# Transformer block: latent attention with rotary parts, then routed gated expert FFN

A Trainium2 kernel in raw Bass, and a series of changes to it. Each change is traced through the code, then its result is given.

The kernel is written with one instruction stream per engine, and hand-placed semaphores order the streams. Attention runs first: projected queries and keys are split into bf16 parts, stacked through `parts_dram` into `qst` and `kst`, and multiplied into PSUM, with row maxima carried as extra rows. A router then selects tokens by sorting and by eight counting steps on the vector engine that use the tensor engine for sums. The FFN runs 64 tiles, 16 for each of four blocks: `up_gate` fills `bank` and `stp`, a mask matmul expands the routing weights, and `down` accumulates into `obank`. The first 48 tiles have their gate product made early by the scalar engine and gpsimd; the rest are made by the vector engine.

## The inputs

The reference program's inputs, by name, type and shape:

~~~text
L0_attn_x: float32 [4, 512, 128]
L0_attn_Wd_q_w: float32 [128, 64]
L0_attn_Wd_q_b: float32 [64]
L0_attn_Wu_q_w: float32 [64, 128]
L0_attn_Wu_q_b: float32 [128]
L0_attn_Wq_r_w: float32 [64, 128]
L0_attn_Wq_r_b: float32 [128]
L0_attn_Wk_r_w: float32 [128, 128]
L0_attn_Wk_r_b: float32 [128]
L0_attn_Wd_kv_w: float32 [128, 64]
L0_attn_Wd_kv_b: float32 [64]
L0_attn_Wu_k_w: float32 [64, 128]
L0_attn_Wu_k_b: float32 [128]
L0_attn_Wu_v_w: float32 [64, 128]
L0_attn_Wu_v_b: float32 [128]
L0_attn_Wo_w: float32 [128, 128]
L0_attn_Wo_b: float32 [128]
L0_ffn_Wr: float32 [128, 64]
L0_ffn_br: float32 [64]
L0_ffn_Wup: float32 [64, 128, 32]
L0_ffn_bup: float32 [64, 32]
L0_ffn_Wgate: float32 [64, 128, 32]
L0_ffn_bgate: float32 [64, 32]
L0_ffn_Wdown: float32 [64, 32, 128]
L0_ffn_bdown: float32 [64, 128]
~~~

## The kernel

This version passes the check below. Parts that the changes do not touch are left out, as marked.

~~~python
from contextlib import ExitStack
import concourse.bass as bass
from concourse import mybir
F32 = mybir.dt.float32
BF16 = mybir.dt.bfloat16
I32 = mybir.dt.int32
ALU = mybir.AluOpType
ACT = mybir.ActivationFunctionType
AX = mybir.AxisListType.X
P = 128
B, S, D = 4, 512, 128
NT = S // P
H, HD = 16, 8
LAT = 64
E, HE = 64, 32
GRP, TOPK = 64, 16
TOK = B * S
BUDGET = TOK // GRP * TOPK
HALF = TOK // 2
NB = HALF // GRP
RUN = S // 2
NE = E * HE // P
EPT = P // HE
SCALE = 1.0 / float(H + LAT + LAT) ** 0.5
EPS = 1e-5
QROWS = 48
MROWS = 2
KST = QROWS + MROWS
NPRE, NPOST = 9, 7
NQ = 4
UQ = 2 * NT
NQUAD = B * NQ
ST_LAG = 28
PV_LAG = 5
PT = 8
SORT = [(m, d) for m in (2 ** k for k in range(1, 11)) for d in [0] + [m >> j for j in range(2, 11) if m >> j]]
STAGES_RUN = sum(m <= 256 for m, _ in SORT)
STAGES_PAIR = sum(m <= 512 for m, _ in SORT)
SLOTS = 16 * NQUAD + ST_LAG + 2 * PV_LAG + 2
EARLY = 3 * NE
DIGITS = 8
WD, WKR, WKRS, WR, WO = 0, 128, 256, 384, 448
WUQ, WQR, WQRS = 0, 128, 256
WUK, WUV = 0, 128
CBD, CCQ, CAQ, CBQ, CCK, CAK, CBK, CUP, CGT = 0, 1, 2, 3, 4, 5, 6, 7, 23
KID, KCOS, KSIN = 0, 128, 640
KTRI, KBLK, KH01, KPAIR, KOTHER, KNEXT, KONE = 0, 128, 256, 384, 512, 640, 768
KEND = 896
def pre_base(b):
    return b * NPRE + max(b - 2, 0) * NPOST
def post_base(b):
    return min(b + 3, B) * NPRE + b * NPOST
def pre_slot(b, k):
    return 64 * (b - 1) + 8 + 3 * k if b else k - NPRE
POST_AT = [34, 37, 40, 43, 51, 54, 61]
def post_slot(b, k):
    return 64 * (b + 1) + POST_AT[k]
def nat_use(n):
    return n + max(0, (n + 12) // 16 - 1)
def mt_use(g):
    return min(16 * (g + 1) + 4, 16 * NQUAD) + g
def build(nc, x, wa, wb, cols, rows, wup, wgate, wdown, bdown, trig, cst, selc, kdig, out):
    ctx = ExitStack()
    with ctx:
        def sb(name, shape, dt=F32):
            return ctx.enter_context(nc.sbuf_tensor(name, shape, dt))
        def sem(name):
            return ctx.enter_context(nc.semaphore(name))
        parts_dram = nc.dram_tensor("parts_dram", (B, 2, 2, 3 * 8, 8 * S), BF16, kind="Internal").ap()
# ... lines 70 to 72 left out
        rows_s = sb("rows_s", [P, 320])
        wup_s = sb("wup_s", [P, NE * P])
        wgate_s = sb("wgate_s", [P, NE * P])
        wdown_s = sb("wdown_s", [P, NE, P])
        bdown_s = sb("bdown_s", [E, P])
        cst_s = sb("cst_s", [P, KEND])
        selc_s = sb("selc_s", [P, 8 * P])
        sel_s = sb("sel_s", [96, 8 * P], BF16)
        kdig_s = sb("kdig_s", [P, DIGITS, 16], I32)
        trig_s = sb("trig_s", [P, 1152])
        ident = trig_s[:, KID:KID + P]
# ... lines 84 to 139 left out
        def tiles(flat, first, count):
            return [flat[:, S * k:S * k + S] for k in range(first, first + count)]
# ... lines 142 to 151 left out
        bank = [ctx.enter_context(nc.psum_tensor(f"bank{i}", [P, 512], F32)) for i in range(2)]
        stp = ctx.enter_context(nc.psum_tensor("stp", [P, 2, 2, S], F32))
        obank = ctx.enter_context(nc.psum_tensor("obank", [P, S], F32))
        misc = ctx.enter_context(nc.psum_tensor("misc", [P, 512], F32))
# ... lines 156 to 165 left out
        parts_ready = sem("parts_ready")
        parts_stored = [sem(f"parts_stored{b}") for b in range(B)]
        stacks_ready = [sem(f"stacks_ready{i}") for i in range(2)]
        nat_filled = sem("nat_filled")
        nat_free = sem("nat_free")
        mparts_ready = sem("mparts_ready")
        mrows_ready = [sem(f"mrows_ready{i}") for i in range(2)]
        st_filled = sem("st_filled")
        exp_done = sem("exp_done")
        pv_done = sem("pv_done")
# ... lines 176 to 184 left out
        rmat_out = sem("rmat_out")
        fsp_ready = sem("fsp_ready")
        fs_ready = sem("fs_ready")
        gate_out = sem("gate_out")
        early_done = sem("early_done")
        den_done = sem("den_done")
        up_filled = sem("up_filled")
        gate_filled = sem("gate_filled")
        mask_filled = sem("mask_filled")
        silu_done = sem("silu_done")
        u_done = sem("u_done")
        h_done = sem("h_done")
        down_done = sem("down_done")
        yT_ready = sem("yT_ready")
        yt_filled = sem("yt_filled")
        y_ready = sem("y_ready")
        stored = [sem("stored0"), sem("stored1")]
        dve_step = sem("dve_step")
        pool_step = sem("pool_step")
        block = ctx.enter_context(nc.Block())
        def h2(q, g1):
            return 4 * (q // 2) + 2 * g1 + q % 2
        @block.sync
        def _(sp):
            sp.dma_start(xin[:, 0], x[0].rearrange("(p i) d -> p i d", i=NT)).then_inc(loaded_x[0], 16)
            for dst, src in ((trig_s[:, KCOS:], trig[:, KCOS:]), (rows_s[:, :], rows[0].partition_broadcast(P))):
                sp.dma_start(dst, src).then_inc(loaded_w, 16)
            for b in range(1, B):
                sp.dma_start(xin[:, b], x[b].rearrange("(p i) d -> p i d", i=NT)).then_inc(loaded_x[b], 16)
            for dst, src in ((wup_s[:, :], wup), (wgate_s[:, :], wgate),
                             (wdown_s[:, :, :], wdown.rearrange("p (n d) -> p n d", n=NE)),
                             (bdown_s[:, :], bdown), (selc_s[0:96, :], selc), (cst_s[:, :], cst),
                             (kdig_s[:, :, :], kdig.rearrange("p (s k) -> p s k", k=16))):
                sp.dma_start(dst, src).then_inc(loaded_ffn, 16)
            def stack(b):
                for a in range(2):
                    sp.wait_ge(parts_ready, 2 * b + a + 1)
                    for hp in range(2):
                        sp.dma_start(parts_dram[b, a, hp].rearrange("(c d) (h t) -> (d h) c t", c=3, h=8),
                                     parts[64 * hp:64 * hp + 64, a]).then_inc(parts_stored[b], 16)
                sp.wait_ge(parts_stored[b], 64)
                if b >= 2:
                    sp.wait_ge(st_filled, 32 * (b - 1))
                for hp in range(2):
                    for r0, reps in ((0, 3), (24, 2), (40, 1)):
                        src = parts_dram[b, 0, hp, 0:8 * reps]
                        r = 64 * hp + r0
                        sp.dma_start(qst[r:r + 8 * reps, b % 2], src.rearrange("r (h t) -> r h t", h=8))\
                          .then_inc(stacks_ready[b % 2], 16)
                    for c in range(6):
                        part = (0, 0, 0, 1, 1, 2)[c]
                        src = parts_dram[b, 1, hp, 8 * part:8 * part + 8]
                        r = 64 * hp + 8 * c
                        sp.dma_start(kst[r:r + 8, b % 2], src.rearrange("r (h t) -> r h t", h=8))\
                          .then_inc(stacks_ready[b % 2], 16)
            def mrows(g):
                b, q = divmod(g, NQ)
                sp.wait_ge(nat_free, mt_use(g) + 1)
                for p in range(MROWS):
                    for hp in range(2):
                        a = h2(q, 0)
                        r, m = 64 * hp + QROWS + p, 4 * p + 2 * hp
                        sp.dma_start(qst[r:r + 1, b % 2, a:a + 3:2, :], mts[m:m + 2, g % 2, :])\
                          .then_inc(mrows_ready[g % 2], 16)
            stack(0)
            for b in range(B):
                for q in range(NQ):
                    if q == 2 and b + 1 < B:
                        stack(b + 1)
                    mrows(NQ * b + q)
            sp.wait_ge(swap_in, 1)
            for k in range(2):
                sp.dma_start(other[64 * k:64 * k + 64, :], ping[0][64 - 64 * k:128 - 64 * k, :]).then_inc(swapped, 16)
            sp.wait_ge(fsp_ready, 3)
            for half in range(2):
                tok = msf.rearrange("e (b h t) -> e b h t", b=B, h=2)[:, :, half]
                sp.dma_start(tok, ping[0][64 * half:64 * half + 64, :].rearrange("e (b t) -> e b t", b=B))\
                  .then_inc(fs_ready, 16)
                for part in range(3):
                    for eg in range(2):
                        r = 64 * half + 32 * eg
                        tok = fs[32 * part:32 * part + 32, eg].rearrange("e (b h t) -> e b h t", b=B, h=2)[:, :, half]
                        sp.dma_start(tok, fsp[r:r + 32, part].rearrange("e (b t) -> e b t", b=B)).then_inc(fs_ready, 16)
            for blk in range(B):
                sp.wait_ge(y_ready, blk + 1)
                sp.dma_start(out[blk].rearrange("(p i) d -> p i d", i=NT), y_s[:, blk % 2])\
                  .then_inc(stored[blk % 2], 16)
            for k in range(2):
                sp.wait_ge(stored[k], 16 * B // 2)
        @block.gpsimd
        def _(pool):
            steps = [0]
            def link(ins):
                steps[0] += 1
                ins.then_inc(pool_step, 1)
                pool.wait_ge(pool_step, steps[0])
            def rsqrt(k):
                pool.wait_ge(var_ready, k + 1)
                pool.tensor_tensor(rstd[:, :], vare[:, :], half_neg[:, :], ALU.pow).then_inc(rstd_ready, 1)
# ... lines 284 to 286 left out
            steps[0] += 1
            pool.memset(kst[:, :, :, :], 1.0).then_inc(vzero, 1)
            pool.wait_ge(pool_step, steps[0])
            v = vaug[:, :, :, :, :].rearrange("p a k (f j) c -> p (a k f) j c", j=2)
            for j in range(2):
                pool.memset(v[:, :, j, 16 * j + 8:16 * j + 9], 1.0).then_inc(vzero, 1)
            pool.wait_ge(loaded_w, 96)
            pool.tensor_copy(identb[:, :], ident).then_inc(consts_ready, 1)
            def split(b):
                for a in range(2):
                    pool.wait_ge(misc_free, pre_base(b) + 5 + 3 * a)
                    link(pool.tensor_tensor(rope[:, a, 2], rope[:, a, 2], rope[:, a, 1], ALU.add))
                    if b:
                        pool.wait_ge(parts_stored[b - 1], 64)
                    link(pool.tensor_copy(parts[:, a, 0], rope[:, a, 2]))
                    link(pool.tensor_tensor(rope[:, a, 1], rope[:, a, 2], parts[:, a, 0], ALU.subtract))
                    link(pool.tensor_copy(parts[:, a, 1], rope[:, a, 1]))
                    pool.tensor_tensor(parts[:, a, 2], rope[:, a, 1], parts[:, a, 1], ALU.subtract)\
                        .then_inc(parts_ready, 1)
            def residual(b):
                pool.wait_ge(loaded_x[b], 16)
                if b:
                    pool.wait_ge(misc_free, post_base(b - 1) + 4)
                pool.tensor_tensor(xbo[:, :, :], xin[:, b],
                                   rows_s[:, 128:256].unsqueeze(1).broadcast_to([P, NT, P]), ALU.add)\
                    .then_inc(xbo_ready, 1)
# ... lines 313 to 326 left out
            pool.wait_ge(loaded_ffn, 112)
            pool.tensor_copy(sel_s[:, :], selc_s[0:96, :]).then_inc(consts_ready, 1)
            pool.wait_ge(pv_done, NT * NQUAD)
            pool.wait_ge(parts_stored[B - 1], 64)
            pool.wait_ge(misc_free, post_base(B - 1) + NPOST)
            for t in range(EARLY):
                pool.wait_ge(silu_done, t + 1)
                pool.wait_ge(gate_out, t + 1)
                pool.tensor_tensor(early_u[t], act_s[:, t % 2], u_s[:, t % 2], ALU.mult).then_inc(early_done, 1)
        @block.scalar
        def _(act):
# ... lines 338 to 364 left out
            def router_exp(b):
                act.wait_ge(logits_ready, b + 1)
                nc.scalar.activation(sc[:, :, :], sc[:, :, :], ACT.Exp).then_inc(rexp_ready, 1)
            def ffn_out(blk):
                act.wait_ge(down_done, NE * (blk + 1))
                if blk:
                    act.wait_ge(yt_filled, blk)
                nc.scalar.activation(yT, obank[:, :], ACT.Copy).then_inc(yT_ready, 1)
            for dst, src in ((trig_s[:, 0:KCOS], trig[:, 0:KCOS]), (wa_s[:, :], wa), (cols_s[:, :], cols), (wb_s[:, :], wb)):
                act.dma_start(dst, src).then_inc(loaded_w, 16)
            act.wait_ge(loaded_w, 96)
            for k in range(2):
                pre_task(0, k)
            for n in range(SLOTS + 64):
                u = (n - ST_LAG) // 2
                if (n - ST_LAG) % 2 == 0 and 0 <= u < UQ * NQUAD:
                    act.wait_ge(st_filled, u + 1)
                    if u >= PT:
                        act.wait_ge(pv_done, (u - PT) // 2 + 1)
                    nc.scalar.activation(pt[:, u % PT], stp[:, u % 2], ACT.Exp, scale=SCALE)\
                        .then_inc(exp_done, 1)
                if (n - ST_LAG) % 2 == 0 and u % UQ == 2 and (u // UQ) % 2 == 0 and 0 < u // UQ <= NQUAD:
# ... lines 387 to 389 left out
                    if g >= NQ:
                        act.wait_ge(misc_filled, post_base(g // NQ - 1) + s + 1)
                    nc.scalar.activation(osb[:, s], obank[:, :], ACT.Copy).then_inc(o_out, 1)
                for b in range(1, B):
                    for k in range(2):
# ... lines 395 to 404 left out
            for t in range(B * NE):
                n = t % NE
                act.wait_ge(up_filled, t + 1)
                if t >= 2:
                    act.wait_ge(early_done, min(t - 1, EARLY))
                if t >= EARLY + 2:
                    act.wait_ge(u_done, t - 1 - EARLY)
                nc.scalar.activation(act_s[:, t % 2], bank[t % 2][:, :], ACT.Silu,
                                     bias=cols_s[:, CUP + n:CUP + n + 1]).then_inc(silu_done, 1)
                if t < EARLY:
                    act.wait_ge(gate_filled, t + 1)
                    nc.scalar.activation(u_s[:, t % 2], stp[:, 0, t % 2], ACT.Identity,
                                         bias=cols_s[:, CGT + n:CGT + n + 1]).then_inc(gate_out, 1)
                if t == EARLY - 1:
                    for blk in range(EARLY // NE - 1):
# ... lines 420 to 424 left out
        def _(pe):
            def tile_w(c):
                return wa_s[:, c:c + P]
# ... lines 428 to 477 left out
            def nat(n):
                g, i = divmod(n, 16)
                b, q = divmod(g, NQ)
                t, g1, hp = i // 4, i // 2 % 2, i % 2
                if i == 0 and q == 0:
                    pe.wait_ge(stacks_ready[b % 2], 16 * 18 * (b // 2 + 1))
                use = nat_use(n)
                if use >= 2:
                    pe.wait_ge(nat_free, use - 1)
                r, h = 64 * hp, h2(q, g1)
                nc.tensor.matmul(bank[use % 2][:, :], qst[r:r + QROWS, b % 2, h, P * t:P * t + P],
                                 kst[r:r + QROWS, b % 2, h, :], start=True, stop=True).then_inc(nat_filled, 1)
            def max_rows(g):
                use = mt_use(g)
                pe.wait_ge(nat_free, use - 1)
                pe.wait_ge(mparts_ready, g + 1)
                o = bank[use % 2][0:4 * MROWS, 0:S // 2].bitcast(BF16)
                for t in range(NT):
                    last = nc.tensor.transpose(o[:, P * t:P * t + P],
                                               mpart[:, g % 2, t].rearrange("p a b -> p (a b)"), identb[:, :])
                last.then_inc(nat_filled, 1)
            def scores(u):
# ... lines 500 to 507 left out
                for hp in range(2):
                    r = 64 * hp
                    last = nc.tensor.matmul(stp[:, u % 2, hp], kst[r:r + KST, b % 2, h, P * kt:P * kt + P],
                                            qst[r:r + KST, b % 2, h, :], start=True, stop=True)
                last.then_inc(st_filled, 1)
            def weigh(v):
                g, kt = divmod(v, NT)
# ... lines 515 to 521 left out
                for hp in range(2):
                    for g1 in range(2):
                        c = 32 * (2 * hp + g1)
                        last = nc.tensor.matmul(obank[c:c + 32, :], vaug[:, b % 2, kt, 8 * hp + h2(q, g1)],
                                                pt[:, (2 * v + g1) % PT, hp], start=(j == 0 and kt == 0),
                                                stop=(j == 1 and kt == NT - 1), tile_position=(0, c))
                last.then_inc(pv_done, 1)
            pe.wait_ge(loaded_w, 96)
            pe.wait_ge(consts_ready, 1)
            for k in range(NPRE):
                pre_task(0, k)
            pe.wait_ge(vzero, 3)
            for n in range(SLOTS + 64):
                if n < 16 * NQUAD:
                    nat(n)
                if n >= 16 and n % 16 == 3 and n // 16 <= NQUAD:
                    max_rows(n // 16 - 1)
                if (n - ST_LAG) % 2 == 0 and n >= ST_LAG:
                    u = (n - ST_LAG) // 2
                    if u < UQ * NQUAD:
                        scores(u)
                    if u >= PV_LAG and (u - PV_LAG) % 4 == 0 and u - PV_LAG < UQ * NQUAD:
                        weigh((u - PV_LAG) // 2)
                        weigh((u - PV_LAG) // 2 + 1)
# ... lines 546 to 552 left out
                            post_task(b, k)
            pe.wait_ge(loaded_ffn, 112)
            def up_gate(t):
                blk, n = divmod(t, NE)
                xb = x2T[:, S * blk:S * blk + S]
                if t >= 2:
                    pe.wait_ge(silu_done, t - 1)
                nc.tensor.matmul(bank[t % 2][:, :], wup_s[:, P * n:P * n + P], xb, start=True, stop=True)\
                    .then_inc(up_filled, 1)
                if t >= 2:
                    pe.wait_ge(gate_out, min(t - 1, EARLY))
                if t >= EARLY + 2:
                    pe.wait_ge(u_done, t - 1 - EARLY)
                nc.tensor.matmul(stp[:, 0, t % 2], wgate_s[:, P * n:P * n + P], xb, start=True, stop=True)\
                    .then_inc(gate_filled, 1)
            for t in range(EARLY):
                up_gate(t)
            def summed(k, jobs):
                pe.wait_ge(rmat_in, k + 1)
                for c, w, mat, rhs in jobs:
                    last = nc.tensor.matmul(misc[:, c:c + w], cst_s[:, mat:mat + P], rhs, start=True, stop=True)
                last.then_inc(rmat_out, 1)
            for s in range(DIGITS):
                summed(s, [(0, 16, KONE, cnt[:, :])])
            summed(DIGITS, [(0, 1, KONE, one[:, 0:1]), (1, NB, KTRI, eq[:, :]), (17, NB, KBLK, eq[:, :]),
                            (33, 1, KH01, one[:, 1:2])])
            pe.wait_ge(rmat_in, DIGITS + 2)
            nc.tensor.transpose(misc[0:1, 0:P], one[:, 4:5], ident).then_inc(rmat_out, 1)
            pe.wait_ge(rmat_in, DIGITS + 3)
            nc.tensor.transpose(misc[:, P:P + 1], trow[0:1, P:2 * P], ident[0:1, 0:1]).then_inc(rmat_out, 1)
            summed(DIGITS + 3, [(0, 2, KPAIR, one[:, 6:8]), (2, B, KOTHER, eqc[:, :]), (2 + B, B, KNEXT, eqc[:, :])])
            pe.wait_ge(fsp_ready, 3)
            for k in range(B * NT):
                b, i = divmod(k, NT)
                for half in range(2):
                    r = 64 * half
                    last = nc.tensor.matmul(misc[r:r + 64, k:k + 1], ping[0][:, RUN * b + i:RUN * b + RUN:NT],
                                            cst_s[:, KBLK + r:KBLK + r + 1], start=True, stop=True)
            last.then_inc(den_done, 1)
            pe.wait_ge(loaded_ffn, 112)
            pe.wait_ge(consts_ready, 2)
            pe.wait_ge(fs_ready, 16 * 14)
            def down(t):
                blk, n = divmod(t, NE)
                pe.wait_ge(h_done, t + 1)
                if n == 0:
                    if blk:
                        pe.wait_ge(yT_ready, blk)
                    nc.tensor.matmul(obank[:, :], bdown_s[:, :], msf[:, S * blk:S * blk + S], start=True, stop=False)
                nc.tensor.matmul(obank[:, :], wdown_s[:, n], h_s[:, t % 3], start=False, stop=n == NE - 1)\
                    .then_inc(down_done, 1)
            def back(blk):
                pe.wait_ge(yT_ready, blk + 1)
                pe.wait_ge(y_ready, blk + 0) if blk else pe.wait_ge(den_done, 1)
                for i in range(NT):
                    last = nc.tensor.transpose(misc[:, P * i:P * i + P], vaug_f[:, 7, i::NT], ident)
                last.then_inc(yt_filled, 1)
            for t in range(B * NE):
                blk, n = divmod(t, NE)
                if t >= EARLY:
                    up_gate(t)
                if t >= 2:
                    pe.wait_ge(h_done, t - 1)
                nc.tensor.matmul(stp[:, 1, t % 2], sel_s[:, P * (n % 8):P * (n % 8) + P],
                                 fs[:, n // 8, S * blk:S * blk + S], start=True, stop=True).then_inc(mask_filled, 1)
                if t >= 2:
                    down(t - 2)
                if n == 5 and blk:
                    back(blk - 1)
            down(B * NE - 2)
            down(B * NE - 1)
            back(B - 1)
        @block.vector
        def _(dve):
            steps = [0]
            V = nc.vector
            def link(ins):
                steps[0] += 1
                ins.then_inc(dve_step, 1)
                dve.wait_ge(dve_step, steps[0])
            def norm_stats(src):
                for i in range(NT):
                    last = V.bn_stats(stats[:, i], src[:, i])
                link(last)
                for i in range(NT):
                    last = V.bn_aggr(mv[:, i], stats[:, i])
                link(last)
                V.tensor_scalar(vare[:, :], mv[:, :, 1], EPS, None, ALU.add).then_inc(var_ready, 1)
            def norm_apply(src, k):
                dve.wait_ge(rstd_ready, k + 1)
                for i in range(NT):
                    last = V.tensor_scalar(xn[:, i], src[:, i], mv[:, i, 0:1], rstd[:, i:i + 1],
                                           ALU.subtract, ALU.mult)
                return last
            first_norm, second_norm = (0, 1, 2, 4), (3, 5, 6, 7)
            def pre_stats(b):
                dve.wait_ge(loaded_x[b], 16)
                norm_stats(xin[:, b])
            def pre_norm(b):
                norm_apply(xin[:, b], first_norm[b]).then_inc(xn_ready, 1)
            def pre_task(b, k):
                dve.wait_ge(misc_filled, pre_base(b) + k + 1)
                if k in (2, 3, 5, 6):
                    a, c = divmod(k - 2, 3)
                    if b:
                        dve.wait_ge(parts_ready, 2 * (b - 1) + a + 1)
                    col = ((CAQ, CBQ), (CAK, CBK))[a][c]
                    V.scalar_tensor_tensor(out=rope[:, a, c], in0=misc[:, :], scalar=cols_s[:, col:col + 1],
                                           in1=(cosT, sinT)[c], op0=ALU.add, op1=ALU.mult).then_inc(misc_free, 1)
                elif k in (4, 7):
                    a = (k - 4) // 3
# ... lines 664 to 667 left out
                elif k == 8:
                    dve.wait_ge(vzero, 3)
                    if b >= 2:
                        dve.wait_ge(pv_done, NT * NQ * (b - 1))
# ... lines 672 to 681 left out
            def post_task(b, k):
                if k in (0, 1, 3, 5):
                    dve.wait_ge(misc_filled, post_base(b) + k + 1)
                if k in (0, 1):
                    m = misc[:, :].rearrange("p (r c) -> p r c", c=16)
                    link(V.reciprocal(rden[:, k], m[:, :, 8]))
                    V.tensor_tensor(ot[:, :, 64 * k:64 * k + 64].rearrange("p i (r d) -> p i r d", d=HD),
                                    misc[:, :].rearrange("p (i r c) -> p i r c", i=NT, c=16)[:, :, :, 0:HD],
                                    rden[:, k].rearrange("p (i r) -> p i r", i=NT)
                                    .unsqueeze(3).broadcast_to([P, NT, 8, HD]), ALU.mult).then_inc(misc_free, 1)
                elif k == 3:
                    dve.wait_ge(xbo_ready, b + 1)
# ... lines 694 to 705 left out
            def router_norm(b):
                dve.wait_ge(rexp_ready, b + 1)
                link(V.tensor_reduce(srow[:, 1], sc[:, :, :], AX, ALU.add))
                link(V.reciprocal(srow[:, 2], srow[:, 1]))
                V.tensor_tensor(sc[:, :, :], sc[:, :, :], srow[:, 2].unsqueeze(2).broadcast_to([P, NT, E]),
                                ALU.mult).then_inc(sc_ready, 1)
            def row_max(n):
                g, i = divmod(n, 16)
                t, c = i // 4, 2 * (i % 2) + i // 2 % 2
                use = nat_use(n)
                dve.wait_ge(nat_filled, use + 1)
                V.tensor_reduce(mx[:, g % 2, t, c:c + 1], bank[use % 2][:, :], AX, ALU.max).then_inc(nat_free, 1)
            def max_parts(g):
                dve.wait_ge(nat_free, nat_use(16 * g + 15) + 1)
                if g >= 2:
                    dve.wait_ge(nat_filled, mt_use(g - 2) + 1)
                m = mx[:, g % 2]
                link(V.tensor_scalar(mpart[:, g % 2, :, 0], m, -1.0, None, ALU.mult))
                V.scalar_tensor_tensor(out=mpart[:, g % 2, :, 1], in0=m, scalar=-1.0, in1=mpart[:, g % 2, :, 0],
                                       op0=ALU.mult, op1=ALU.subtract).then_inc(mparts_ready, 1)
            def max_rows(g):
                use = mt_use(g)
                dve.wait_ge(nat_filled, use + 1)
                if g >= 2:
                    dve.wait_ge(mrows_ready[g % 2], 32 * MROWS * (g // 2))
                V.tensor_copy(mts[:, g % 2, :], bank[use % 2][0:4 * MROWS, 0:S // 2].bitcast(BF16))\
                    .then_inc(nat_free, 1)
            def exchange(top_d, low_d, top_s, low_s):
                V.tensor_tensor(top_d, top_s, low_s, ALU.max)
                link(V.tensor_tensor(low_d, top_s, low_s, ALU.min))
# ... lines 736 to 748 left out
            def sort_b(b, ks):
                dve.wait_ge(misc_free, post_base(b) + NPOST)
                for k in ks:
                    sort_stage(k, RUN * b, RUN * b + RUN)
            def merge(b2, ks):
                for k in ks:
                    sort_stage(k, S * (b2 - 1), S * b2)
# ... lines 756 to 811 left out
            def ask():
                asks[0] += 1
                V.engine_nop().then_inc(rmat_in, 1)
                dve.wait_ge(rmat_out, asks[0])
            for s in range(DIGITS):
# ... lines 817 to 821 left out
                link(V.scalar_tensor_tensor(out=pick[:, :], in0=misc[:, 0:16], scalar=float(BUDGET),
                                            in1=cand[:, :].bitcast(F32), op0=ALU.is_ge, op1=ALU.mult))
                link(V.tensor_reduce(prefix[:, :].bitcast(F32), pick[:, :], AX, ALU.max))
            least = prefix[:, :].bitcast(F32)
# ... lines 826 to 828 left out
            link(V.tensor_copy(rt[:, 0:34], misc[:, 0:34]))
            V.tensor_scalar(one[:, 2:3], rt[:, 0:1], -1.0, float(BUDGET), ALU.mult, ALU.add)
            link(V.tensor_tensor_scan(gr[:, 0], rt[:, 17:33], rt[:, 17:33], 0.0, ALU.add, ALU.max))
            link(V.scalar_tensor_tensor(out=gr[:, 1], in0=gr[:, 0], scalar=rt[:, 33:34], in1=rt[:, 1:17],
                                        op0=ALU.add, op1=ALU.add))
            link(V.tensor_tensor(gr[:, 2], gr[:, 1], rt[:, 17:33], ALU.subtract))
            link(V.scalar_tensor_tensor(out=gr[:, 3], in0=gr[:, 2], scalar=one[:, 2:3], in1=eq[:, :],
                                        op0=ALU.is_lt, op1=ALU.mult))
            link(V.tensor_tensor(gr[:, 4], gr[:, 3], gt[:, :], ALU.add))
            V.tensor_reduce(one[:, 7:8], gr[:, 4], AX, ALU.add)
            link(V.tensor_scalar(gr[:, 5], gr[:, 4], -3.0, 3.0, ALU.mult, ALU.add))
            link(V.tensor_tensor(gr[:, 0], gr[:, 5], gmin[:, :], ALU.max))
            link(V.tensor_reduce(one[:, 4:5], gr[:, 0], AX, ALU.min))
# ... lines 842 to 847 left out
            link(V.tensor_copy(one[:, 5:6], misc[:, P:P + 1]))
            V.tensor_scalar(ping[0][:, :], scT[:, :], one[:, 5:6], None, ALU.is_gt, ALU.add, accum_out=one[:, 6:7])
            link(V.tensor_scalar(ping[1][:, :], scT[:, :], one[:, 5:6], None, ALU.is_equal))
            link(V.tensor_reduce(eqc[:, :], ping[1][:, :].rearrange("p (b t) -> p b t", b=B), AX, ALU.add))
            ask()
            link(V.tensor_copy(rt[:, 0:2 + 2 * B], misc[:, 0:2 + 2 * B]))
            link(V.scalar_tensor_tensor(out=one[:, 9:10], in0=rt[:, 1:2], scalar=float(GRP), in1=rt[:, 0:1],
                                        op0=ALU.mult, op1=ALU.subtract))
            link(V.tensor_tensor_scan(eqo[:, 0], rt[:, 2:2 + B], rt[:, 2:2 + B], 0.0, ALU.add, ALU.max))
            link(V.tensor_tensor(eqo[:, 1], eqo[:, 0], rt[:, 2 + B:2 + 2 * B], ALU.subtract))
            link(V.tensor_tensor_scan(other[:, :], ping[1][:, :], ping[1][:, :], 0.0, ALU.add, ALU.max))
            o_ = other[:, :].rearrange("p (b t) -> p b t", b=B)
            link(V.tensor_tensor(o_, o_, eqo[:, 1].unsqueeze(2).broadcast_to([P, B, RUN]), ALU.add))
            link(V.scalar_tensor_tensor(out=other[:, :], in0=other[:, :], scalar=one[:, 9:10], in1=ping[1][:, :],
                                        op0=ALU.is_le, op1=ALU.mult))
            link(V.tensor_tensor(ping[0][:, :], ping[0][:, :], other[:, :], ALU.add))
            link(V.tensor_tensor(ping[0][:, :], ping[0][:, :], scT[:, :], ALU.mult))
            V.engine_nop().then_inc(fsp_ready, 1)
            link(V.tensor_copy(fsp[:, 0], ping[0][:, :]))
            link(V.tensor_tensor(ping[1][:, :], ping[0][:, :], fsp[:, 0], ALU.subtract))
            link(V.tensor_copy(fsp[:, 1], ping[1][:, :]))
            V.engine_nop().then_inc(fsp_ready, 1)
            V.tensor_tensor(fsp[:, 2], ping[1][:, :], fsp[:, 1], ALU.subtract).then_inc(fsp_ready, 1)
            dve.wait_ge(den_done, 1)
            link(V.tensor_scalar(rtok[:, :], misc[:, 0:NT * B], 1e-6, None, ALU.add))
            link(V.reciprocal(rtok[:, :], rtok[:, :]))
            def finish(blk):
                dve.wait_ge(yt_filled, blk + 1)
                if blk >= 2:
                    dve.wait_ge(stored[blk % 2], 16 * (blk // 2))
                for i in range(NT):
                    k = NT * blk + i
                    last = V.scalar_tensor_tensor(out=y_s[:, blk % 2, i], in0=misc[:, P * i:P * i + P],
                                                  scalar=rtok[:, k:k + 1], in1=x2[:, blk, i],
                                                  op0=ALU.mult, op1=ALU.add)
                last.then_inc(y_ready, 1)
            for t in range(B * NE):
                blk, n = divmod(t, NE)
                if t < EARLY:
                    u = early_u[t]
                    dve.wait_ge(early_done, t + 1)
                else:
                    u = u_s[:, t % 2]
                    dve.wait_ge(gate_filled, t + 1)
                    dve.wait_ge(silu_done, t + 1)
                    if t >= 2:
                        dve.wait_ge(h_done, t - 1)
                    V.scalar_tensor_tensor(out=u, in0=stp[:, 0, t % 2], scalar=cols_s[:, CGT + n:CGT + n + 1],
                                           in1=act_s[:, t % 2], op0=ALU.add, op1=ALU.mult).then_inc(u_done, 1)
                    dve.wait_ge(u_done, t + 1 - EARLY)
                dve.wait_ge(mask_filled, t + 1)
                if t >= 3:
                    dve.wait_ge(down_done, t - 2)
                V.tensor_tensor(h_s[:, t % 3], stp[:, 1, t % 2], u, ALU.mult).then_inc(h_done, 1)
                if n == 6 and blk:
                    finish(blk - 1)
            finish(B - 1)
    return nc
def kernel(**inputs):
    import numpy as np
    import concourse.bacc as bacc
    from concourse.bass_utils import run_bass_kernel_spmd as run
    f = {k: np.asarray(v) for k, v in inputs.items()}
    a = {k[8:]: v for k, v in f.items() if k.startswith("L0_attn_")}
    m = {k[7:]: v for k, v in f.items() if k.startswith("L0_ffn_")}
    order = np.arange(D).reshape(2, 8, HD).transpose(0, 2, 1).reshape(-1)
    swap = order ^ 1
    worder = np.arange(D).reshape(2, 2, 2, 2, HD).transpose(1, 0, 2, 3, 4).reshape(-1)
    wa = np.concatenate([a["Wd_q_w"], a["Wd_kv_w"], a["Wk_r_w"][:, order], a["Wk_r_w"][:, swap],
# ... lines 917 to 919 left out
    cols = np.concatenate([np.concatenate([a["Wd_q_b"], a["Wd_kv_b"]])[:, None],
                           a["Wu_q_b"][order][:, None], a["Wq_r_b"][order][:, None], a["Wq_r_b"][swap][:, None],
                           a["Wu_k_b"][order][:, None], a["Wk_r_b"][order][:, None], a["Wk_r_b"][swap][:, None],
                           m["bup"].reshape(NE, P).T, m["bgate"].reshape(NE, P).T], axis=1)
    rows = np.concatenate([a["Wu_v_b"], a["Wo_b"], m["br"]])[None]
    wup = m["Wup"].transpose(1, 0, 2).reshape(D, E * HE)
    wgate = m["Wgate"].transpose(1, 0, 2).reshape(D, E * HE)
    wdown = m["Wdown"].reshape(NE, P, D).transpose(1, 0, 2).reshape(P, NE * D)
    one = np.float32(1)
    ids = np.arange(D // 2, dtype=np.float32)
# ... lines 930 to 933 left out
    p = np.arange(P)
    half, ex = p // E, p % E
    same = half[:, None] == half[None, :]
    trig = np.concatenate([np.eye(P, dtype=np.float32), cos[order // 2], sin[order // 2] * sign], axis=1)
    cst = np.concatenate([
        (same & (ex[:, None] < ex[None, :])), same, (half[:, None] < half[None, :]),
        (ex[:, None] == ex[None, :]), (ex[:, None] == ex[None, :]) & ~same,
        (ex[:, None] == ex[None, :]) & (half[:, None] > half[None, :]),
        np.ones((P, P))], axis=1).astype(np.float32)
    selc = np.zeros((3, 32, 8, EPT, HE), np.float32)
# ... lines 944 to 954 left out
    args = [nc.dram_tensor(k, v.shape, mybir.dt.from_np(v.dtype), kind="ExternalInput").ap() for k, v in arrays.items()]
    out = nc.dram_tensor("out", (B, S, D), F32, kind="ExternalOutput").ap()
# ... lines 957 to 960 left out
~~~

## The check

Each version is built for the chip and then run in the instruction-level simulator with its race detector on. The run must end, and the outputs must be finite and agree with the reference within bounds. A version can fail by a data race (a PSUM bank conflict among them), a semaphore race, a deadlock, NaN or inf, wrong values, a read of memory that it has not written, or a refusal by the build. The simulator fills memory that was never written with NaN and refuses most reads of bytes that still belong to an earlier tile.

## Change 1, to the kernel above

~~~diff
--- before.py
+++ after.py
@@ -38,6 +38,8 @@
 STAGES_PAIR = sum(m <= 512 for m, _ in SORT)
 SLOTS = 16 * NQUAD + ST_LAG + 2 * PV_LAG + 2
 EARLY = 3 * NE
+EARLY_FIRST, EARLY_DIGIT, EARLY_COUNT = 34, 1, 2
+DIRECT = 8
 DIGITS = 8
 WD, WKR, WKRS, WR, WO = 0, 128, 256, 384, 448
 WUQ, WQR, WQRS = 0, 128, 256
@@ -255,12 +257,15 @@
             sp.wait_ge(swap_in, 1)
             for k in range(2):
                 sp.dma_start(other[64 * k:64 * k + 64, :], ping[0][64 - 64 * k:128 - 64 * k, :]).then_inc(swapped, 16)
-            sp.wait_ge(fsp_ready, 3)
+            sp.wait_ge(fsp_ready, 1)
             for half in range(2):
                 tok = msf.rearrange("e (b h t) -> e b h t", b=B, h=2)[:, :, half]
                 sp.dma_start(tok, ping[0][64 * half:64 * half + 64, :].rearrange("e (b t) -> e b t", b=B))\
                   .then_inc(fs_ready, 16)
-                for part in range(3):
+            for part in range(3):
+                if part:
+                    sp.wait_ge(fsp_ready, 1 + part)
+                for half in range(2):
                     for eg in range(2):
                         r = 64 * half + 32 * eg
                         tok = fs[32 * part:32 * part + 32, eg].rearrange("e (b h t) -> e b h t", b=B, h=2)[:, :, half]
@@ -565,7 +570,7 @@
                     pe.wait_ge(u_done, t - 1 - EARLY)
                 nc.tensor.matmul(stp[:, 0, t % 2], wgate_s[:, P * n:P * n + P], xb, start=True, stop=True)\
                     .then_inc(gate_filled, 1)
-            for t in range(EARLY):
+            for t in range(EARLY_FIRST):
                 up_gate(t)
             def summed(k, jobs):
                 pe.wait_ge(rmat_in, k + 1)
@@ -574,13 +579,20 @@
                 last.then_inc(rmat_out, 1)
             for s in range(DIGITS):
                 summed(s, [(0, 16, KONE, cnt[:, :])])
+                for k in range(EARLY_DIGIT):
+                    up_gate(EARLY_FIRST + s * EARLY_DIGIT + k)
+            done = EARLY_FIRST + DIGITS * EARLY_DIGIT
             summed(DIGITS, [(0, 1, KONE, one[:, 0:1]), (1, NB, KTRI, eq[:, :]), (17, NB, KBLK, eq[:, :]),
                             (33, 1, KH01, one[:, 1:2])])
             pe.wait_ge(rmat_in, DIGITS + 2)
             nc.tensor.transpose(misc[0:1, 0:P], one[:, 4:5], ident).then_inc(rmat_out, 1)
             pe.wait_ge(rmat_in, DIGITS + 3)
             nc.tensor.transpose(misc[:, P:P + 1], trow[0:1, P:2 * P], ident[0:1, 0:1]).then_inc(rmat_out, 1)
+            for k in range(EARLY_COUNT):
+                up_gate(done + k)
             summed(DIGITS + 3, [(0, 2, KPAIR, one[:, 6:8]), (2, B, KOTHER, eqc[:, :]), (2 + B, B, KNEXT, eqc[:, :])])
+            for t in range(done + EARLY_COUNT, EARLY):
+                up_gate(t)
             pe.wait_ge(fsp_ready, 3)
             for k in range(B * NT):
                 b, i = divmod(k, NT)
@@ -591,15 +603,31 @@
             last.then_inc(den_done, 1)
             pe.wait_ge(loaded_ffn, 112)
             pe.wait_ge(consts_ready, 2)
-            pe.wait_ge(fs_ready, 16 * 14)
+            def mask(t):
+                blk, n = divmod(t, NE)
+                if t >= 2:
+                    pe.wait_ge(h_done, t - 1)
+                if t == DIRECT:
+                    pe.wait_ge(fs_ready, 16 * 14)
+                if t < DIRECT:
+                    for half in range(2):
+                        r = 64 * half
+                        for part in range(3):
+                            last = nc.tensor.matmul(stp[:, 1 - half, t % 2, 0:RUN], sel_s[r:r + 32, P * n:P * n + P],
+                                                    fsp[r:r + 32, part, RUN * blk:RUN * blk + RUN],
+                                                    start=part == 0, stop=part == 2)
+                else:
+                    last = nc.tensor.matmul(stp[:, 1, t % 2], sel_s[:, P * (n % 8):P * (n % 8) + P],
+                                            fs[:, n // 8, S * blk:S * blk + S], start=True, stop=True)
+                last.then_inc(mask_filled, 1)
             def down(t):
                 blk, n = divmod(t, NE)
                 pe.wait_ge(h_done, t + 1)
-                if n == 0:
-                    if blk:
-                        pe.wait_ge(yT_ready, blk)
-                    nc.tensor.matmul(obank[:, :], bdown_s[:, :], msf[:, S * blk:S * blk + S], start=True, stop=False)
-                nc.tensor.matmul(obank[:, :], wdown_s[:, n], h_s[:, t % 3], start=False, stop=n == NE - 1)\
+                if n == 0 and blk:
+                    pe.wait_ge(yT_ready, blk)
+                if n == NE - 1:
+                    nc.tensor.matmul(obank[:, :], bdown_s[:, :], msf[:, S * blk:S * blk + S], start=False, stop=False)
+                nc.tensor.matmul(obank[:, :], wdown_s[:, n], h_s[:, t % 3], start=n == 0, stop=n == NE - 1)\
                     .then_inc(down_done, 1)
             def back(blk):
                 pe.wait_ge(yT_ready, blk + 1)
@@ -611,10 +639,7 @@
                 blk, n = divmod(t, NE)
                 if t >= EARLY:
                     up_gate(t)
-                if t >= 2:
-                    pe.wait_ge(h_done, t - 1)
-                nc.tensor.matmul(stp[:, 1, t % 2], sel_s[:, P * (n % 8):P * (n % 8) + P],
-                                 fs[:, n // 8, S * blk:S * blk + S], start=True, stop=True).then_inc(mask_filled, 1)
+                mask(t)
                 if t >= 2:
                     down(t - 2)
                 if n == 5 and blk:
@@ -862,8 +887,8 @@
                                         op0=ALU.is_le, op1=ALU.mult))
             link(V.tensor_tensor(ping[0][:, :], ping[0][:, :], other[:, :], ALU.add))
             link(V.tensor_tensor(ping[0][:, :], ping[0][:, :], scT[:, :], ALU.mult))
+            link(V.tensor_copy(fsp[:, 0], ping[0][:, :]))
             V.engine_nop().then_inc(fsp_ready, 1)
-            link(V.tensor_copy(fsp[:, 0], ping[0][:, :]))
             link(V.tensor_tensor(ping[1][:, :], ping[0][:, :], fsp[:, 0], ALU.subtract))
             link(V.tensor_copy(fsp[:, 1], ping[1][:, :]))
             V.engine_nop().then_inc(fsp_ready, 1)
@@ -898,7 +923,14 @@
                 dve.wait_ge(mask_filled, t + 1)
                 if t >= 3:
                     dve.wait_ge(down_done, t - 2)
-                V.tensor_tensor(h_s[:, t % 3], stp[:, 1, t % 2], u, ALU.mult).then_inc(h_done, 1)
+                if t < DIRECT:
+                    for half in range(2):
+                        c = RUN * half
+                        last = V.tensor_tensor(h_s[:, t % 3, c:c + RUN], stp[:, 1 - half, t % 2, 0:RUN],
+                                               u[:, c:c + RUN], ALU.mult)
+                    last.then_inc(h_done, 1)
+                else:
+                    V.tensor_tensor(h_s[:, t % 3], stp[:, 1, t % 2], u, ALU.mult).then_inc(h_done, 1)
                 if n == 6 and blk:
                     finish(blk - 1)
             finish(B - 1)
~~~

The change spreads the early `up_gate` calls among the router's counting steps, splits the `fs` copies by part, builds the first eight masks directly from `fsp`, and adds `bdown_s` at each block's last tile. Two things are to be checked: whether `fsp[:, 0]` is complete when `fsp_ready` reaches 1, and whether the scalar engine has read `stp[:, 0, t % 2]` before `mask` writes there.

`link` adds `.then_inc(dve_step, 1)` to an instruction and then waits for that count. The diff places `link(V.tensor_copy(fsp[:, 0], ping[0][:, :]))` in front of `V.engine_nop().then_inc(fsp_ready, 1)`, so the nop follows the copy's completion. `fsp[:, 0]` is complete at count 1.

`EARLY` is 48. The scalar engine reads `stp[:, 0, t % 2]` for t = 0 to 47 and raises `gate_out` once per read. The strongest wait on it before the masks is in `up_gate(47)`: `pe.wait_ge(gate_out, min(t - 1, EARLY))` asks for 46, which covers reads 0 to 45. The waits that follow, on `fsp_ready`, `loaded_ffn` and `consts_ready`, count no scalar read.

`mask(0)` skips the `h_done` wait because t < 2. Its second half has `1 - half` = 0 and writes `stp[:, 0, 0, 0:RUN]`, the 2 KiB bank that read 46 uses. Nothing orders the two. The Trainium skill's page "PSUM — Partial Sum Buffer" states that two engines on one bank and quadrant at once collide. `mask(1)` stands in the same position against read 47.

Verdict: it fails with a data race.

Result: the version failed with a data race.

~~~text
PsumBankConflict: PSUM bank conflict (core 0): PE WRITE(stp) and the earlier Activation READ(stp) both use PSUM bank 2, partitions 0-31, and nothing orders them: the earlier instruction is Activation instruction #258 and engine PE is only synchronized with Activation instructions through #256. Two engines may not access one 2048-byte PSUM bank within the same 32-partition quadrant at the same time, reads included and whether or not their bytes overlap (here partitions 0-127 on Activation and 0-127 on PE): the bank is one single-ported RAM per partition and the hardware does not arbitrate. On trn2 the NEFF runs to completion and NRT reports TRAINIUM_NC_ERROR_TYPE_PSUM_COLLISION (NRT_EXEC_COMPLETED_WITH_ERR, code 1004), a colliding read can return corrupted data and a colliding Activation or DVE write is mostly dropped; measured for every pairing of a PE write, an Activation read or write and a DVE read or write in one block, clean across quadrants and across banks. Order the two with a semaphore wait, or put them on different banks. (neuron-cc's scheduler fences such pairs, in a pass concourse does not run; Tile serializes the accesses to each PSUM bank.)
[cut]
~~~

## Change 2, to the kernel above

~~~diff
--- before.py
+++ after.py
@@ -38,6 +38,8 @@
 STAGES_PAIR = sum(m <= 512 for m, _ in SORT)
 SLOTS = 16 * NQUAD + ST_LAG + 2 * PV_LAG + 2
 EARLY = 3 * NE
+EARLY_FIRST, EARLY_DIGIT, EARLY_COUNT = 30, 1, 2
+DIRECT = 5
 DIGITS = 8
 WD, WKR, WKRS, WR, WO = 0, 128, 256, 384, 448
 WUQ, WQR, WQRS = 0, 128, 256
@@ -201,6 +203,11 @@
         stored = [sem("stored0"), sem("stored1")]
         dve_step = sem("dve_step")
         pool_step = sem("pool_step")
+        def pre_bank(b, k):
+            if b:
+                return misc[:, :]
+            return (misc[:, :], bank[0][:, :], bank[1][:, :], stp[:, 0, 0], stp[:, 0, 1], stp[:, 1, 0],
+                    stp[:, 1, 1], obank[:, :], misc[:, :])[k]
         block = ctx.enter_context(nc.Block())
         def h2(q, g1):
             return 4 * (q // 2) + 2 * g1 + q % 2
@@ -222,21 +229,24 @@
                     for hp in range(2):
                         sp.dma_start(parts_dram[b, a, hp].rearrange("(c d) (h t) -> (d h) c t", c=3, h=8),
                                      parts[64 * hp:64 * hp + 64, a]).then_inc(parts_stored[b], 16)
-                sp.wait_ge(parts_stored[b], 64)
-                if b >= 2:
-                    sp.wait_ge(st_filled, 32 * (b - 1))
-                for hp in range(2):
-                    for r0, reps in ((0, 3), (24, 2), (40, 1)):
-                        src = parts_dram[b, 0, hp, 0:8 * reps]
-                        r = 64 * hp + r0
-                        sp.dma_start(qst[r:r + 8 * reps, b % 2], src.rearrange("r (h t) -> r h t", h=8))\
-                          .then_inc(stacks_ready[b % 2], 16)
-                    for c in range(6):
-                        part = (0, 0, 0, 1, 1, 2)[c]
-                        src = parts_dram[b, 1, hp, 8 * part:8 * part + 8]
-                        r = 64 * hp + 8 * c
-                        sp.dma_start(kst[r:r + 8, b % 2], src.rearrange("r (h t) -> r h t", h=8))\
-                          .then_inc(stacks_ready[b % 2], 16)
+                    sp.wait_ge(parts_stored[b], 32 * (a + 1))
+                    if b < 2:
+                        sp.wait_ge(vzero, 1)
+                    if b >= 2 and a == 0:
+                        sp.wait_ge(st_filled, 32 * (b - 1))
+                    for hp in range(2):
+                        for r0, reps in ((0, 3), (24, 2), (40, 1)):
+                            r = 64 * hp + r0
+                            if a == 0:
+                                sp.dma_start(qst[r:r + 8 * reps, b % 2],
+                                             parts_dram[b, 0, hp, 0:8 * reps].rearrange("r (h t) -> r h t", h=8))\
+                                  .then_inc(stacks_ready[b % 2], 16)
+                            else:
+                                part = 3 - reps
+                                src = parts_dram[b, 1, hp, 8 * part:8 * part + 8]
+                                sp.dma_start(kst[r:r + 8 * reps, b % 2],
+                                             src.unsqueeze(0).broadcast_to([reps, 8, 8 * S]))\
+                                  .then_inc(stacks_ready[b % 2], 16)
             def mrows(g):
                 b, q = divmod(g, NQ)
                 sp.wait_ge(nat_free, mt_use(g) + 1)
~~~

The change makes `stack` load `qst` and `kst` separately as each part is stored, replaces six `kst` copies per half by three broadcast copies, and adds a helper `pre_bank` and constants. Two things are to be checked: whether `stacks_ready` reaches the count for which `nat` waits, and whether each broadcast source delivers its part's rows in the order and shape that `kst` expects.

For b = 0, `nat` issues `pe.wait_ge(stacks_ready[b % 2], 16 * 18 * (b // 2 + 1))`, a wait for 288. In the changed `stack(0)` each part issues one DMA for each of two halves and three row groups: 6 into `qst` and 6 into `kst`. Twelve DMAs of 16 bring `stacks_ready[0]` to 192, which is 96 short.

For `kst`, `part = 3 - reps` gives parts 0, 1 and 2 for reps 3, 2 and 1. The broadcast walks repetition, row, column, so eight rows of 4096 values repeat down `kst[r:r + 8 * reps, b % 2]`. These are the rows that the six copies filled, so the order holds.

The shortfall closes a circle. The tensor engine stands before `nat(0)`, so `nat_filled` stays 0. `row_max(0)` on the vector engine waits for `nat_filled` 1, so `nat_free` stays 0. The sync engine, in `mrows(0)`, waits for `nat_free` to reach `mt_use(0) + 1` = 21. The next DMAs that raise `stacks_ready[0]` belong to `stack(2)`, behind that wait. None of the three can advance.

Verdict: it deadlocks.

Result: the version deadlocked.

~~~text
DeadlockException: Deadlock detected!
simulate(): machine quiescent with 37 timeline(s) still parked — deadlock:
  core 0 I-1331: parked on DeviceAcquire { device: Engine { engine: PE, component: WAIT_STAGE }, role: OTHER, parts: DeviceParts { mask: 65535, mode: 0 } }
  core 0 I-1331: parked on SemWait { wait: SyncWait { sync_type: semaphore, id: 118, ant_name: Some("stacks_ready0"), wait_mode: sem_ge_imm, wait_value: Some(288), wait_reg: None }, receive_overhead_ns: 29 }
  core 0 I-1332: parked on DeviceAcquire { device: Engine { engine: PE, component: WAIT_STAGE }, role: OTHER, parts: DeviceParts { mask: 65535, mode: 0 } }
  core 0 I-1334: parked on DeviceAcquire { device: Engine { engine: PE, component: WAIT_STAGE }, role: OTHER, parts: DeviceParts { mask: 65535, mode: 0 } }
[cut]
~~~

## Change 3, to the kernel above

~~~diff
--- before.py
+++ after.py
@@ -38,6 +38,8 @@
 STAGES_PAIR = sum(m <= 512 for m, _ in SORT)
 SLOTS = 16 * NQUAD + ST_LAG + 2 * PV_LAG + 2
 EARLY = 3 * NE
+EARLY_FIRST, EARLY_DIGIT, EARLY_COUNT = 34, 1, 2
+DIRECT = 8
 DIGITS = 8
 WD, WKR, WKRS, WR, WO = 0, 128, 256, 384, 448
 WUQ, WQR, WQRS = 0, 128, 256
@@ -255,12 +257,15 @@
             sp.wait_ge(swap_in, 1)
             for k in range(2):
                 sp.dma_start(other[64 * k:64 * k + 64, :], ping[0][64 - 64 * k:128 - 64 * k, :]).then_inc(swapped, 16)
-            sp.wait_ge(fsp_ready, 3)
+            sp.wait_ge(fsp_ready, 1)
             for half in range(2):
                 tok = msf.rearrange("e (b h t) -> e b h t", b=B, h=2)[:, :, half]
                 sp.dma_start(tok, ping[0][64 * half:64 * half + 64, :].rearrange("e (b t) -> e b t", b=B))\
                   .then_inc(fs_ready, 16)
-                for part in range(3):
+            for part in range(3):
+                if part:
+                    sp.wait_ge(fsp_ready, 1 + part)
+                for half in range(2):
                     for eg in range(2):
                         r = 64 * half + 32 * eg
                         tok = fs[32 * part:32 * part + 32, eg].rearrange("e (b h t) -> e b h t", b=B, h=2)[:, :, half]
@@ -565,7 +570,7 @@
                     pe.wait_ge(u_done, t - 1 - EARLY)
                 nc.tensor.matmul(stp[:, 0, t % 2], wgate_s[:, P * n:P * n + P], xb, start=True, stop=True)\
                     .then_inc(gate_filled, 1)
-            for t in range(EARLY):
+            for t in range(EARLY_FIRST):
                 up_gate(t)
             def summed(k, jobs):
                 pe.wait_ge(rmat_in, k + 1)
@@ -574,13 +579,20 @@
                 last.then_inc(rmat_out, 1)
             for s in range(DIGITS):
                 summed(s, [(0, 16, KONE, cnt[:, :])])
+                for k in range(EARLY_DIGIT):
+                    up_gate(EARLY_FIRST + s * EARLY_DIGIT + k)
+            done = EARLY_FIRST + DIGITS * EARLY_DIGIT
             summed(DIGITS, [(0, 1, KONE, one[:, 0:1]), (1, NB, KTRI, eq[:, :]), (17, NB, KBLK, eq[:, :]),
                             (33, 1, KH01, one[:, 1:2])])
             pe.wait_ge(rmat_in, DIGITS + 2)
             nc.tensor.transpose(misc[0:1, 0:P], one[:, 4:5], ident).then_inc(rmat_out, 1)
             pe.wait_ge(rmat_in, DIGITS + 3)
             nc.tensor.transpose(misc[:, P:P + 1], trow[0:1, P:2 * P], ident[0:1, 0:1]).then_inc(rmat_out, 1)
+            for k in range(EARLY_COUNT):
+                up_gate(done + k)
             summed(DIGITS + 3, [(0, 2, KPAIR, one[:, 6:8]), (2, B, KOTHER, eqc[:, :]), (2 + B, B, KNEXT, eqc[:, :])])
+            for t in range(done + EARLY_COUNT, EARLY):
+                up_gate(t)
             pe.wait_ge(fsp_ready, 3)
             for k in range(B * NT):
                 b, i = divmod(k, NT)
@@ -591,15 +603,32 @@
             last.then_inc(den_done, 1)
             pe.wait_ge(loaded_ffn, 112)
             pe.wait_ge(consts_ready, 2)
-            pe.wait_ge(fs_ready, 16 * 14)
+            pe.wait_ge(gate_out, EARLY)
+            def mask(t):
+                blk, n = divmod(t, NE)
+                if t >= 2:
+                    pe.wait_ge(h_done, t - 1)
+                if t == DIRECT:
+                    pe.wait_ge(fs_ready, 16 * 14)
+                if t < DIRECT:
+                    for half in range(2):
+                        r = 64 * half
+                        for part in range(3):
+                            last = nc.tensor.matmul(stp[:, 1 - half, t % 2, 0:RUN], sel_s[r:r + 32, P * n:P * n + P],
+                                                    fsp[r:r + 32, part, RUN * blk:RUN * blk + RUN],
+                                                    start=part == 0, stop=part == 2)
+                else:
+                    last = nc.tensor.matmul(stp[:, 1, t % 2], sel_s[:, P * (n % 8):P * (n % 8) + P],
+                                            fs[:, n // 8, S * blk:S * blk + S], start=True, stop=True)
+                last.then_inc(mask_filled, 1)
             def down(t):
                 blk, n = divmod(t, NE)
                 pe.wait_ge(h_done, t + 1)
-                if n == 0:
-                    if blk:
-                        pe.wait_ge(yT_ready, blk)
-                    nc.tensor.matmul(obank[:, :], bdown_s[:, :], msf[:, S * blk:S * blk + S], start=True, stop=False)
-                nc.tensor.matmul(obank[:, :], wdown_s[:, n], h_s[:, t % 3], start=False, stop=n == NE - 1)\
+                if n == 0 and blk:
+                    pe.wait_ge(yT_ready, blk)
+                if n == NE - 1:
+                    nc.tensor.matmul(obank[:, :], bdown_s[:, :], msf[:, S * blk:S * blk + S], start=False, stop=False)
+                nc.tensor.matmul(obank[:, :], wdown_s[:, n], h_s[:, t % 3], start=n == 0, stop=n == NE - 1)\
                     .then_inc(down_done, 1)
             def back(blk):
                 pe.wait_ge(yT_ready, blk + 1)
@@ -611,10 +640,7 @@
                 blk, n = divmod(t, NE)
                 if t >= EARLY:
                     up_gate(t)
-                if t >= 2:
-                    pe.wait_ge(h_done, t - 1)
-                nc.tensor.matmul(stp[:, 1, t % 2], sel_s[:, P * (n % 8):P * (n % 8) + P],
-                                 fs[:, n // 8, S * blk:S * blk + S], start=True, stop=True).then_inc(mask_filled, 1)
+                mask(t)
                 if t >= 2:
                     down(t - 2)
                 if n == 5 and blk:
~~~

The change spreads the early `up_gate` calls among the counting steps, starts the `fs` copies at a lower `fsp_ready` count, and computes the first eight masks from `fsp` into two half-width regions of `stp`. Two things are to be checked: whether `fsp[:, 0]` is written before `fsp_ready` reaches 1, and whether the vector engine's `h_s` product reads the `stp` regions that `mask` fills.

The vector engine's code still reads `V.engine_nop().then_inc(fsp_ready, 1)` and only after it `link(V.tensor_copy(fsp[:, 0], ping[0][:, :]))`. Count 1 therefore says that the last product into `ping[0]` is done, and nothing about `fsp[:, 0]`. The sync engine now passes at `sp.wait_ge(fsp_ready, 1)`, issues the two `msf` copies, and goes on to part 0, where `if part:` skips any further wait. Those four DMAs read `fsp[r:r + 32, 0]` while the vector engine may still be writing it. The write and the read are unordered: a data race.

For t < 8, `mask` puts tokens 0 to 255 in `stp[:, 1, t % 2, 0:RUN]` and tokens 256 to 511 in `stp[:, 0, t % 2, 0:RUN]`. The product still reads all 512 columns of `stp[:, 1, t % 2]`, so its upper 256 columns are not mask values. This second fault gives wrong values. It comes later, because the tensor engine starts masks after `pe.wait_ge(fsp_ready, 3)`, while the racing copies are issued at count 1.

Verdict: it fails with a data race.

Result: the version failed with a data race.

~~~text
RaceCondition: Single-core race (core 0)
READ(kst) without proper synchronization with prior op WRITE(kst) which is DVE instruction #925, but this READ is only synchronized with DVE instructions through #924. The current op is SDMA packets on HWDGE queue of SP (qSPDynamicHW) engines 0,1,2,3,4,5,6,7,8,9,10,11,12,13,14,15 (#169 on engine 0).
Prior Instruction I-5350 : DVE TensorCopy out=[dt.bfloat16@kst_set:[[8192, 128], [1, 1024]]] in=[dt.float32@ping0_set:[[1024, 128], [1, 1024]]]  update:S[dve_step]++1
Current Instruction I-253 :  SP DMACopy out=[dt.bfloat16@qst_set:[[8192, 32], [512, 4], [1, 256]]] in=[dt.bfloat16@kst_set:[[8192, 32], [256, 4], [1, 256]]] queue=qSPDynamicHW mode=Copy oob_is_err=True cce_op=AluOpType.bypass single_packet=False ant_dge_precooked=False  update:S[fs_ready]+=16
~~~

## Change 4, to the kernel above

This one passes the check and is taken as given; a later change starts from it.

~~~diff
--- before.py
+++ after.py
@@ -260,7 +260,10 @@
                 tok = msf.rearrange("e (b h t) -> e b h t", b=B, h=2)[:, :, half]
                 sp.dma_start(tok, ping[0][64 * half:64 * half + 64, :].rearrange("e (b t) -> e b t", b=B))\
                   .then_inc(fs_ready, 16)
-                for part in range(3):
+            for part in range(3):
+                if part:
+                    sp.wait_ge(fsp_ready, 1 + part)
+                for half in range(2):
                     for eg in range(2):
                         r = 64 * half + 32 * eg
                         tok = fs[32 * part:32 * part + 32, eg].rearrange("e (b h t) -> e b h t", b=B, h=2)[:, :, half]
~~~

## Change 5, on top of change 4

~~~diff
--- before.py
+++ after.py
@@ -38,6 +38,8 @@
 STAGES_PAIR = sum(m <= 512 for m, _ in SORT)
 SLOTS = 16 * NQUAD + ST_LAG + 2 * PV_LAG + 2
 EARLY = 3 * NE
+EARLY_FIRST, EARLY_DIGIT, EARLY_COUNT = 34, 1, 2
+DIRECT = 8
 DIGITS = 8
 WD, WKR, WKRS, WR, WO = 0, 128, 256, 384, 448
 WUQ, WQR, WQRS = 0, 128, 256
@@ -568,7 +570,7 @@
                     pe.wait_ge(u_done, t - 1 - EARLY)
                 nc.tensor.matmul(stp[:, 0, t % 2], wgate_s[:, P * n:P * n + P], xb, start=True, stop=True)\
                     .then_inc(gate_filled, 1)
-            for t in range(EARLY):
+            for t in range(EARLY_FIRST):
                 up_gate(t)
             def summed(k, jobs):
                 pe.wait_ge(rmat_in, k + 1)
@@ -577,13 +579,20 @@
                 last.then_inc(rmat_out, 1)
             for s in range(DIGITS):
                 summed(s, [(0, 16, KONE, cnt[:, :])])
+                for k in range(EARLY_DIGIT):
+                    up_gate(EARLY_FIRST + s * EARLY_DIGIT + k)
+            done = EARLY_FIRST + DIGITS * EARLY_DIGIT
             summed(DIGITS, [(0, 1, KONE, one[:, 0:1]), (1, NB, KTRI, eq[:, :]), (17, NB, KBLK, eq[:, :]),
                             (33, 1, KH01, one[:, 1:2])])
             pe.wait_ge(rmat_in, DIGITS + 2)
             nc.tensor.transpose(misc[0:1, 0:P], one[:, 4:5], ident).then_inc(rmat_out, 1)
             pe.wait_ge(rmat_in, DIGITS + 3)
             nc.tensor.transpose(misc[:, P:P + 1], trow[0:1, P:2 * P], ident[0:1, 0:1]).then_inc(rmat_out, 1)
+            for k in range(EARLY_COUNT):
+                up_gate(done + k)
             summed(DIGITS + 3, [(0, 2, KPAIR, one[:, 6:8]), (2, B, KOTHER, eqc[:, :]), (2 + B, B, KNEXT, eqc[:, :])])
+            for t in range(done + EARLY_COUNT, EARLY):
+                up_gate(t)
             pe.wait_ge(fsp_ready, 3)
             for k in range(B * NT):
                 b, i = divmod(k, NT)
@@ -594,15 +603,32 @@
             last.then_inc(den_done, 1)
             pe.wait_ge(loaded_ffn, 112)
             pe.wait_ge(consts_ready, 2)
-            pe.wait_ge(fs_ready, 16 * 14)
+            pe.wait_ge(gate_out, EARLY)
+            def mask(t):
+                blk, n = divmod(t, NE)
+                if t >= 2:
+                    pe.wait_ge(h_done, t - 1)
+                if t == DIRECT:
+                    pe.wait_ge(fs_ready, 16 * 14)
+                if t < DIRECT:
+                    for half in range(2):
+                        r = 64 * half
+                        for part in range(3):
+                            last = nc.tensor.matmul(stp[:, 1 - half, t % 2, 0:RUN], sel_s[r:r + 32, P * n:P * n + P],
+                                                    fsp[r:r + 32, part, RUN * blk:RUN * blk + RUN],
+                                                    start=part == 0, stop=part == 2)
+                else:
+                    last = nc.tensor.matmul(stp[:, 1, t % 2], sel_s[:, P * (n % 8):P * (n % 8) + P],
+                                            fs[:, n // 8, S * blk:S * blk + S], start=True, stop=True)
+                last.then_inc(mask_filled, 1)
             def down(t):
                 blk, n = divmod(t, NE)
                 pe.wait_ge(h_done, t + 1)
-                if n == 0:
-                    if blk:
-                        pe.wait_ge(yT_ready, blk)
-                    nc.tensor.matmul(obank[:, :], bdown_s[:, :], msf[:, S * blk:S * blk + S], start=True, stop=False)
-                nc.tensor.matmul(obank[:, :], wdown_s[:, n], h_s[:, t % 3], start=False, stop=n == NE - 1)\
+                if n == 0 and blk:
+                    pe.wait_ge(yT_ready, blk)
+                if n == NE - 1:
+                    nc.tensor.matmul(obank[:, :], bdown_s[:, :], msf[:, S * blk:S * blk + S], start=False, stop=False)
+                nc.tensor.matmul(obank[:, :], wdown_s[:, n], h_s[:, t % 3], start=n == 0, stop=n == NE - 1)\
                     .then_inc(down_done, 1)
             def back(blk):
                 pe.wait_ge(yT_ready, blk + 1)
@@ -614,10 +640,7 @@
                 blk, n = divmod(t, NE)
                 if t >= EARLY:
                     up_gate(t)
-                if t >= 2:
-                    pe.wait_ge(h_done, t - 1)
-                nc.tensor.matmul(stp[:, 1, t % 2], sel_s[:, P * (n % 8):P * (n % 8) + P],
-                                 fs[:, n // 8, S * blk:S * blk + S], start=True, stop=True).then_inc(mask_filled, 1)
+                mask(t)
                 if t >= 2:
                     down(t - 2)
                 if n == 5 and blk:
@@ -865,8 +888,8 @@
                                         op0=ALU.is_le, op1=ALU.mult))
             link(V.tensor_tensor(ping[0][:, :], ping[0][:, :], other[:, :], ALU.add))
             link(V.tensor_tensor(ping[0][:, :], ping[0][:, :], scT[:, :], ALU.mult))
+            link(V.tensor_copy(fsp[:, 0], ping[0][:, :]))
             V.engine_nop().then_inc(fsp_ready, 1)
-            link(V.tensor_copy(fsp[:, 0], ping[0][:, :]))
             link(V.tensor_tensor(ping[1][:, :], ping[0][:, :], fsp[:, 0], ALU.subtract))
             link(V.tensor_copy(fsp[:, 1], ping[1][:, :]))
             V.engine_nop().then_inc(fsp_ready, 1)
@@ -901,7 +924,14 @@
                 dve.wait_ge(mask_filled, t + 1)
                 if t >= 3:
                     dve.wait_ge(down_done, t - 2)
-                V.tensor_tensor(h_s[:, t % 3], stp[:, 1, t % 2], u, ALU.mult).then_inc(h_done, 1)
+                if t < DIRECT:
+                    for half in range(2):
+                        c = RUN * half
+                        last = V.tensor_tensor(h_s[:, t % 3, c:c + RUN], stp[:, 1 - half, t % 2, 0:RUN],
+                                               u[:, c:c + RUN], ALU.mult)
+                    last.then_inc(h_done, 1)
+                else:
+                    V.tensor_tensor(h_s[:, t % 3], stp[:, 1, t % 2], u, ALU.mult).then_inc(h_done, 1)
                 if n == 6 and blk:
                     finish(blk - 1)
             finish(B - 1)
~~~

The change spreads the early `up_gate` calls among the counting steps, computes the first eight masks from `fsp` in two halves of `stp`, and adds `bdown_s` at the end of each block's accumulation. Two things are to be checked: whether all scalar-engine reads of `stp[:, 0]` for early gates precede the writes of `mask`, and whether `obank` accumulates each block's terms exactly once.

Early `up_gate` calls number 34, then 8 in the digit loop, 2 more, and the range from 44 to 48: 48 in all, each index once. For t < `EARLY` the scalar engine raises `gate_out` once, on the read of `stp[:, 0, t % 2]` itself. `pe.wait_ge(gate_out, EARLY)` asks for 48 and stands before the first `mask`, so all early reads precede its writes. For t >= 2, `mask(t)` waits for `h_done` t - 1; for t = 2 to 9 that increment sits on the second half-product of tile t - 2, so both regions have been read, and from t = 10 it sits on the single full-width product.

In `down`, n = 0 has `start=True` and overwrites `obank`; n = 1 to 14 add; at n = 15 the `bdown_s` matmul adds, then the last `wdown_s` matmul. That is 16 products and one bias per block. `down_done` counts only `wdown_s` matmuls, and matmuls complete in program order, as the Trainium skill's page "TensorE: Matmul & The Clock Gate" states, so 16 covers the bias. The bias first reads `msf` in `down(15)`, called at t = 17, after `mask(8)` has waited for `fs_ready` 224.

Verdict: it passes the check.

Result: the version passed the check.

## Change 6, on top of change 5

~~~diff
--- before.py
+++ after.py
@@ -257,7 +257,7 @@
             sp.wait_ge(swap_in, 1)
             for k in range(2):
                 sp.dma_start(other[64 * k:64 * k + 64, :], ping[0][64 - 64 * k:128 - 64 * k, :]).then_inc(swapped, 16)
-            sp.wait_ge(fsp_ready, 3)
+            sp.wait_ge(fsp_ready, 1)
             for half in range(2):
                 tok = msf.rearrange("e (b h t) -> e b h t", b=B, h=2)[:, :, half]
                 sp.dma_start(tok, ping[0][64 * half:64 * half + 64, :].rearrange("e (b t) -> e b t", b=B))\
@@ -640,7 +640,10 @@
                 blk, n = divmod(t, NE)
                 if t >= EARLY:
                     up_gate(t)
-                mask(t)
+                if t >= 2:
+                    pe.wait_ge(h_done, t - 1)
+                nc.tensor.matmul(stp[:, 1, t % 2], sel_s[:, P * (n % 8):P * (n % 8) + P],
+                                 fs[:, n // 8, S * blk:S * blk + S], start=True, stop=True).then_inc(mask_filled, 1)
                 if t >= 2:
                     down(t - 2)
                 if n == 5 and blk:
~~~

The change lets the sync engine start the `msf` and `fs` copies once `fsp_ready` reaches 1, and replaces the call of `mask` by one full-width matmul from `fs` for every tile. Two things are to be checked: whether the tensor engine's reads of `fs` and `msf` are ordered after the DMAs counted by `fs_ready`, and whether the `h_s` product for `t < DIRECT` reads mask values from both `stp` regions.

The only wait of the tensor engine on the copies, `pe.wait_ge(fs_ready, 16 * 14)`, stands inside `mask`, under `if t == DIRECT`. The diff removes the call of `mask`, so that line is never reached. The inlined matmul reads `fs[:, n // 8, S * blk:S * blk + S]` from t = 0. Before it the tensor engine has waited for `fsp_ready` 3, `gate_out` 48, `loaded_ffn` and `consts_ready`. `fsp_ready` says that the vector engine wrote `fsp`; it does not say that the sync engine's DMAs from `fsp` into `fs` have landed. Tile 0 therefore reads `fs` with no order against those DMAs: a data race. The `bdown_s` matmul in `down(15)` reads `msf` equally unordered, but later.

The product for t < 8 takes its second half from `stp[:, 0, t % 2, 0:RUN]`. The new matmul writes only `stp[:, 1, t % 2]`, so that region still holds gate values from `up_gate(46)` or `up_gate(47)`. This second fault makes tokens 256 to 511 wrong. The product waits for `mask_filled`, so the racing read comes first.

Verdict: it fails with a data race.

Result: the version failed with a data race.

~~~text
RaceCondition: Single-core race (core 0)
READ(qst) without proper synchronization with prior op WRITE(qst) that updates fs_ready to 48, but this READ only waited on fs_ready >= 0. The prior op is SDMA packets on HWDGE queue of SP (qSPDynamicHW) engines 0,1,2,3,4,5,6,7,8,9,10,11,12,13,14,15 (#169 on engine 0).
Prior Instruction I-253 :  SP DMACopy out=[dt.bfloat16@qst_set:[[8192, 32], [512, 4], [1, 256]]] in=[dt.bfloat16@kst_set:[[8192, 32], [256, 4], [1, 256]]] queue=qSPDynamicHW mode=Copy oob_is_err=True cce_op=AluOpType.bypass single_packet=False ant_dge_precooked=False  update:S[fs_ready]+=16
[cut]
~~~
